# A change to a kernel

A Trainium2 kernel in raw Bass for eight cores. Each change is traced through the code before it is run; then its result is given, and at the end why.

## The inputs

From the reference program:

~~~python
kernel_name = 'mk_sandwich_d1_jaxref_1024_7beb0c'
def setup_inputs(seed: int = 0):
    np.random.seed(seed)
    _w = jnp.asarray
    def _L0_attn_setup():
        import jax, jax.numpy as jnp
        import numpy as np
        NUM_HEADS = 16
        HEAD_DIM = 64
        DIM = NUM_HEADS * HEAD_DIM
        SCALE = HEAD_DIM ** (-0.25)
        key = jax.random.key(seed)
        ks = jax.random.split(key, 6)
        B, L = (2, 2048)
        s = DIM ** (-0.5)
        return {'x': jax.random.normal(ks[0], (B, L, DIM), dtype=jnp.float32), 'Wq': jax.random.normal(ks[1], (DIM, DIM), dtype=jnp.float32) * s, 'Wk': jax.random.normal(ks[2], (DIM, DIM), dtype=jnp.float32) * s, 'Wv': jax.random.normal(ks[3], (DIM, DIM), dtype=jnp.float32) * s, 'Wo': jax.random.normal(ks[4], (DIM, DIM), dtype=jnp.float32) * s, 'bo': jnp.zeros((DIM,), dtype=jnp.float32)}
    _L0_attn_in = _L0_attn_setup()
    def _L0_ffn_setup():
        import jax, jax.numpy as jnp
        import numpy as np
        D_IN, D_HID = (1024, 4096)
        def _ternary(key, shape):
            return jax.random.randint(key, shape, -1, 2).astype(jnp.float32)
        def _tlin(x, w, s):
            return jnp.einsum('bsi,oi->bso', x, w) * s
        key = jax.random.key(seed)
        ks = jax.random.split(key, 12)
        inv = lambda fan: 1.0 / np.sqrt(fan).astype(np.float32)
        return {'x': jax.random.normal(ks[0], (4, 2048, D_IN), dtype=jnp.float32), 'w1_w': _ternary(ks[1], (D_HID, D_IN)), 'w1_s': jax.random.uniform(ks[2], (D_HID,), dtype=jnp.float32) * inv(D_IN), 'w2_w': _ternary(ks[3], (D_HID, D_IN)), 'w2_s': jax.random.uniform(ks[4], (D_HID,), dtype=jnp.float32) * inv(D_IN), 'h1_w': _ternary(ks[5], (D_HID, D_HID)), 'h1_s': jax.random.uniform(ks[6], (D_HID,), dtype=jnp.float32) * inv(D_HID), 'h2_w': _ternary(ks[7], (D_HID, D_HID)), 'h2_s': jax.random.uniform(ks[8], (D_HID,), dtype=jnp.float32) * inv(D_HID), 'w3_w': _ternary(ks[9], (D_IN, D_HID)), 'w3_s': jax.random.uniform(ks[10], (D_IN,), dtype=jnp.float32) * inv(D_HID)}
    _L0_ffn_in = _L0_ffn_setup()
    _d = {
        "L0_attn_x": _L0_attn_in["x"],
        "L0_attn_Wq": _L0_attn_in["Wq"],
        "L0_attn_Wk": _L0_attn_in["Wk"],
        "L0_attn_Wv": _L0_attn_in["Wv"],
        "L0_attn_Wo": _L0_attn_in["Wo"],
        "L0_attn_bo": _L0_attn_in["bo"],
        "L0_ffn_w1_w": _L0_ffn_in["w1_w"],
        "L0_ffn_w1_s": _L0_ffn_in["w1_s"],
        "L0_ffn_w2_w": _L0_ffn_in["w2_w"],
        "L0_ffn_w2_s": _L0_ffn_in["w2_s"],
        "L0_ffn_h1_w": _L0_ffn_in["h1_w"],
        "L0_ffn_h1_s": _L0_ffn_in["h1_s"],
        "L0_ffn_h2_w": _L0_ffn_in["h2_w"],
        "L0_ffn_h2_s": _L0_ffn_in["h2_s"],
        "L0_ffn_w3_w": _L0_ffn_in["w3_w"],
        "L0_ffn_w3_s": _L0_ffn_in["w3_s"],
    }
    _x0 = _d["L0_attn_x"]
    _d["L0_attn_x"] = jax.random.normal(jax.random.fold_in(jax.random.key(seed), 1), (8, 4096, 1024), dtype=_x0.dtype)
    del _x0
    return _d
~~~

## The kernel

This version passes the check below. Parts that the changes do not touch are left out, as marked.

~~~python
import contextlib
import numpy as np
import concourse.bass as bass
import concourse.mybir as mybir
from concourse.bass_utils import run_bass_kernel_spmd
F32 = mybir.dt.float32
BF16 = mybir.dt.bfloat16
I32 = mybir.dt.int32
AF = mybir.ActivationFunctionType
ALU = mybir.AluOpType
EPS = 1e-5
T, D, HID, NHP = 4096, 1024, 4096, 8
DC = D // 128
HC = HID // 128
NU = T // 128
NB = T // 512
NP = NB * NHP
BPP = 16
NK = NP * BPP
NSLOT = 5
def make_order():
    base = []
    def group(key, n):
        base.append(("mm", key, n))
    def point(*what):
        base.append(("at",) + what)
    for u in range(4):
        base.append(("T", u))
    for g in range(NB):
        todo = [("K", 0, g)] + [("V", 0, 4 * g + i) for i in range(4)]
        if g == 0:
            todo.append(("Q", 0, 0))
        for i, key in enumerate(todo):
            group(key, DC)
            if g + 1 < NB and i < 4:
                base.append(("T", 4 * (g + 1) + i))
    late = [("Q", hp, g) for g in (2, 3, 4) for hp in range(NHP)]
    early = [("Q", hp, g) for g in (1, 5, 6, 7) for hp in range(NHP)]
    for key in [("K", 1, g) for g in range(6)]:
        group(key, DC)
    for hp in range(NHP):
        point("pair", hp)
        todo = []
        if hp < NHP - 1:
            todo += [("K", hp + 1, g) for g in range(0 if hp else 6, NB)] + [("Q", hp + 1, 0)]
        if hp < 3:
            todo += [("V", 1, c) for c in range(11 * hp, min(11 * hp + 11, NU))]
        else:
            n = 4 if hp < NHP - 1 else 16
            todo += early[4 * (hp - 3):4 * (hp - 3) + n]
        for key in todo:
            group(key, DC)
    for key in late[:8]:
        group(key, DC)
    late = late[8:]
    for b in range(NB + 1):
        def between(i):
            if b:
                group(("W", b - 1, i // 4, i % 4), HC)
            else:
                for key in late[2 * i:2 * i + 2]:
                    group(key, DC)
        if b < NB:
            point("z", b)
            for t in range(4):
                group(("Z", b, 0, t), NHP)
            for t in range(4):
                group(("Z", b, 1, t), NHP)
                if t:
                    point("res", b, t - 1)
            between(0)
            point("res", b, 3)
            point("ln2", b, 0)
            between(1)
            point("ln2", b, 1)
            group(("X", b, 0), 1)
            between(2)
            point("ln2", b, 2)
            group(("X", b, 1), 1)
            between(3)
            point("ln2", b, 3)
            group(("X", b, 2), 1)
            between(4)
            group(("X", b, 3), 1)
            between(5)
            between(6)
            between(7)
        else:
            for i in range(8):
                between(i)
            break
        if b:
            point("ln3", b - 1)
        for s in range(HC // 4 + 1):
            if s < HC // 4:
                for i in range(4):
                    group(("U", b, 4 * s + i), DC)
                    if b and s == 1:
                        point("fin", b - 1, i)
            if s:
                for i in range(4):
                    group(("G", b, 4 * s - 4 + i), DC)
        for s in range(2):
            for oc in range(HC):
                group(("H", b, s, oc), HC)
    point("ln3", NB - 1)
    for t in range(4):
        point("fin", NB - 1, t)
    z_at, pair_at, p = {}, [], 0
    for it in base:
        if it[0] == "mm":
            p += it[2]
        elif it[:2] == ("at", "z"):
            z_at[it[2]] = p
        elif it[:2] == ("at", "pair"):
            pair_at.append(p)
    fall = []
    lead, gap = 8, 10
    for b in range(NB):
        end = z_at[b] - lead * gap - 16
        if b == 0:
            to = pair_at[1:] + [end]
            for hp in range(NHP):
                fall += [pair_at[hp] + i * (to[hp] - pair_at[hp]) // BPP for i in range(BPP)]
        else:
            fall += [start + i * gap for i in range(lead)]
            first = start + lead * gap
            n = NHP * BPP - lead
            fall += [first + i * (end - first) // n for i in range(n)]
        start = end
    for i in range(lead):
        fall.append(start + i * gap)
    order, p, k = [], 0, 0
    due, after = [], []
    def bursts():
        nonlocal k
        while k < len(fall) and fall[k] <= p:
            order.append(("B", k))
            for a in after:
                if a[1] < 2:
                    order.append(("at", "recip", a[0], a[1]))
                else:
                    order.append(("at", "scale", a[0]))
                a[1] += 1
            after[:] = [a for a in after if a[1] < 3]
            if k >= BPP and k % BPP == 3:
                due.append(k // BPP - 1)
            k += 1
    for it in base:
        if it[0] != "mm":
            order.append(it)
            continue
        for i in due:
            order.append(("mm", ("N", i), 0, 1))
            after.append([i, 0])
        due.clear()
        lo = 0
        for j in range(it[2]):
            n = len(order)
            if k < len(fall) and fall[k] <= p:
                if j > lo:
                    order.append(("mm", it[1], lo, j))
                    lo = j
                bursts()
            p += 1
        order.append(("mm", it[1], lo, it[2]))
    assert k == len(fall) and not due and not after
    return order
GROUP_LEN = {"K": DC, "Q": DC, "V": DC, "Z": NHP, "X": 1, "N": 1, "U": DC, "G": DC,
             "H": HC, "W": HC}
def build_program():
    ORDER = make_order()
    FX, EVN, kq, KQ = {}, {}, 0, {}
    n_act = n_dve = 0
    for it in ORDER:
        if it[0] == "mm" and it[3] == GROUP_LEN[it[1][0]]:
            key = it[1]
            FX[key] = len(FX)
            if key[0] in "KQV":
                n_act += 1
                EVN[key] = n_act
                if key[0] in "KQ":
                    KQ[key] = kq
                    kq += 1
            else:
                n_dve += 1
                EVN[key] = n_dve
    BY_FX = {i: key for key, i in FX.items()}
    WB = {}
    for what in ([("wo", i) for i in range(2)]
                 + [(w, s) for s in range(HC // 4) for w in ("w1", "w2")]
                 + [(w, oc) for w in ("h1", "h2") for oc in range(HC)]
                 + [("w3", i) for i in range(8)]):
        WB[what] = len(WB)
    USES = {}
    SLABS = []
    def slab_of(key, j):
        kind = key[0]
        if kind == "Z":
            return key[1], "wo", key[2]
        if kind == "U":
            return key[1], "w1", key[2] // 4
        if kind == "G":
            return key[1], "w2", key[2] // 4
        if kind == "H":
            return key[1], ("h1", "h2")[key[2]], key[3]
        return key[1], "w3", key[2] * 4 + j // 8
    for it in ORDER:
        if it[0] == "mm" and it[1][0] in "ZUGHW":
            for j in range(it[2], it[3]):
                use = slab_of(it[1], j)
                if use not in USES:
                    USES[use] = len(SLABS)
                    SLABS.append(None)
                SLABS[USES[use]] = (use[1:], it[1], j)
    nc = bass.Bass("TRN2", target_bir_lowering=False)
    x_h = nc.dram_tensor("x", [T, D], F32, kind="ExternalInput").ap()
    wk_h = nc.dram_tensor("Wk", [128, NHP * D], F32, kind="ExternalInput").ap()
    wq_h = nc.dram_tensor("Wq", [128, NHP * D], F32, kind="ExternalInput").ap()
    wv_h = nc.dram_tensor("Wv", [2, 128, DC * 512], F32, kind="ExternalInput").ap()
    bo_h = nc.dram_tensor("bo", [D], F32, kind="ExternalInput").ap()
    w_h = {"wo": nc.dram_tensor("Wo", [2, 128, 4096], F32, kind="ExternalInput").ap()}
    for nm, n in (("w1", HC // 4), ("w2", HC // 4), ("h1", HC), ("h2", HC), ("w3", 8)):
        w_h[nm] = nc.dram_tensor(nm + "w", [n, 128, 4096], F32, kind="ExternalInput").ap()
    scl_h = {nm: nc.dram_tensor(nm + "s", [128, HC], F32, kind="ExternalInput").ap()
             for nm in ("w1", "w2", "h1", "h2")}
    w3s_h = nc.dram_tensor("w3s", [D], F32, kind="ExternalInput").ap()
    out_h = nc.dram_tensor("out", [T, D], F32, kind="ExternalOutput").ap()
    k_s = nc.dram_tensor("k_s", [NHP, 128, T], BF16, kind="Internal").ap()
    q_s = nc.dram_tensor("q_s", [NHP, 128, T], BF16, kind="Internal").ap()
    v_s = nc.dram_tensor("v_s", [NHP, 128, T], BF16, kind="Internal").ap()
    y_s = nc.dram_tensor("y_s", [T, D], F32, kind="Internal").ap()
    wb_s = nc.dram_tensor("wb_s", [len(WB), 128, 4096], BF16, kind="Internal").ap()
    with contextlib.ExitStack() as top:
        top.enter_context(nc.allow_low_precision(reason="bf16 matmul operand staging"))
        base = (nc.sbuf_base + 31) // 32 * 32
        top.enter_context(nc.sbuf_tensor("arena", [128, 207 * 512], BF16))
        def at(name, cols, dt, kb):
            return nc.alloc_sbuf_tensor_at(name, [128, cols], dt, offset=base + int(kb * 1024))
        def sem(name):
            return top.enter_context(nc.semaphore(name))
# ... lines 242 to 247 left out
        oS, rs = at("oS", 512, F32, 54), at("rs", 512, F32, 56)
        oT = at("oT", NHP * 512, BF16, 58)
        lnT = at("lnT", DC * 512, BF16, 66)
        HBa = at("HBa", HC * 512, BF16, 74)
        HBb = at("HBb", HC * 512, BF16, 106)
        ftm = at("ftm", 4 * D, F32, 106)
        zb = [at(f"zb{t}", D, F32, 122 + 4 * t) for t in range(4)]
        tmpg = [at(f"tmpg{i}", 2048, F32, 122 + 8 * i) for i in range(2)]
        slab = [at(f"slab{i}", 4096, BF16, 138 + 8 * i) for i in range(NSLOT)]
        stmp = [at(f"stmp{i}", 2048, BF16, 178 + 4 * i) for i in range(2)]
        htmp = [at(f"htmp{i}", 1024, F32, 178 + 4 * i) for i in range(2)]
        xy = [at(f"xy{i}", D, F32, 186 + 4 * i) for i in range(2)]
        bo_sb, s3b = at("bo_sb", D, F32, 194), at("s3b", D, F32, 198)
        lnT1 = [at(f"lnT1_{g}", DC * 512, BF16, 74 + 8 * g) for g in range(NB)]
        wk, wq = at("wk", NHP * D, BF16, 138), at("wq", NHP * D, BF16, 162)
        wv = at("wv", DC * 512, BF16, 154)
        xr = [xy[0], xy[1], at("xr2", D, F32, 24), at("xr3", D, F32, 28)]
        l2tm = [at("l2tm0", D, BF16, 178), at("l2tm1", D, BF16, 180)]
# ... lines 266 to 276 left out
        bst3 = at("bst3", 12, F32, 204 + 3 / 16)
        mv1 = at("mv1", 8, F32, 204 + 4 / 16)
        rs1 = at("rs1", 8, F32, 204 + 5 / 16)
        mvz = at("mvz", 8, F32, 204 + 6 / 16)
        rsz = at("rsz", 8, F32, 204 + 7 / 16)
        mv2 = at("mv2", 8, F32, 204 + 8 / 16)
        rs2 = at("rs2", 8, F32, 204 + 9 / 16)
        mv3 = at("mv3", 8, F32, 204 + 10 / 16)
        rs3 = at("rs3", 8, F32, 204 + 11 / 16)
        PS = top.enter_context(nc.psum_tensor("PS", [128, 8 * 512], F32))
        def bank(i):
            return PS[:, i * 512:(i + 1) * 512]
        def bank16(i):
            return bank(i).bitcast(BF16)
        def gbank(key):
            return 6 + FX[key] % 2
        iota_done, consts_done = sem("iota_done"), sem("consts_done")
        x_ld = [sem(f"x_ld{i}") for i in range(4)]
        s1_st, s1_v, s1_a, s1_r, ln1_n = (sem("s1_st"), sem("s1_v"), sem("s1_a"), sem("s1_r"),
                                          sem("ln1_n"))
        t1_tr, t1_ev = sem("t1_tr"), sem("t1_ev")
        wk_ld = [sem("wk_ld0"), sem("wk_ld")]
        wq_ld = [sem("wq_ld0"), sem("wq_ld")]
        wv_ld = sem("wv_ld")
        cast = [sem(f"cast{i}") for i in range(4)]
        slab_ld = [sem(f"slab_ld{i}") for i in range(NSLOT)]
        g_mm, a_ev, d_ev, w_free = sem("g_mm"), sem("a_ev"), sem("d_ev"), sem("w_free")
        kst_st = [sem(f"kst_st{i}") for i in range(4)]
        vst_st = [sem(f"vst_st{i}") for i in range(2)]
        kv_ld = [sem(f"kv_ld{i}") for i in range(2)]
        s_mm, p_exp, p_sum, o_done, os_ev = (sem("s_mm"), sem("p_exp"), sem("p_sum"),
                                             sem("o_done"), sem("os_ev"))
        os_c = sem("os_c")
        hi_ev, lo_s, lo_ev, rs_r, o_norm = (sem("hi_ev"), sem("lo_s"), sem("lo_ev"),
                                            sem("rs_r"), sem("o_norm"))
        xy_ld = [sem(f"xy_ld{i}") for i in range(2)]
        xy_use = sem("xy_use")
        c_ld = sem("c_ld")
        z_st, z_v, z_a, z_r, z_n = (sem("z_st"), sem("z_v"), sem("z_a"), sem("z_r"), sem("z_n"))
        l2_st, l2_v, l2_a, l2_r, l2_n = (sem("l2_st"), sem("l2_v"), sem("l2_a"), sem("l2_r"),
                                         sem("l2_n"))
        l3_st, l3_v, l3_a, l3_r, l3_n = (sem("l3_st"), sem("l3_v"), sem("l3_a"), sem("l3_r"),
                                         sem("l3_n"))
        y_st = [sem(f"y_st{t}") for t in range(4)]
        silu_ev, gelu_ev, out_st = sem("silu_ev"), sem("gelu_ev"), sem("out_st")
        def drained(key):
            return (a_ev if key[0] in "KQV" else d_ev), EVN[key]
        def done(key):
            return g_mm, FX[key] + 1
        def ends(it):
            return it[0] == "mm" and it[3] == GROUP_LEN[it[1][0]]
        def released(n):
            what, key, j = SLABS[n]
            if key[0] == "W" and j % 32 != 31:
                return w_free, key[1] * 6 + key[2] * 3 + j // 8 + 1
            return done(key)
        def x_use(b, t):
            return 8 * b - 4 + t if b else t
        def f_use(b, t):
            return (8 * b + 8 if b < NB - 1 else 8 * NB - 4) + t
        def sync_prog(e):
            for nm in ("w1", "w2", "h1", "h2"):
# ... lines 339 to 341 left out
            def load_pair(i):
                b, hp = divmod(i, NHP)
                if b == 0:
                    for r in range(2):
                        e.wait_ge(vst_st[r], 16 * 4 * (hp // 4 + 1))
                last = max(KQ["Q", hp, b], KQ["K", hp, NB - 1])
                for r in range(4):
                    e.wait_ge(kst_st[r], 16 * len(range(r, last + 1, 4)))
                if i >= 2:
                    e.wait_ge(o_done, i - 1)
                e.dma_start(kT[i % 2][:, :], k_s[hp]).then_inc(kv_ld[i % 2], 16)
                e.dma_start(qT[i % 2][:, :], q_s[hp][:, b * 512:(b + 1) * 512]) \
                    .then_inc(kv_ld[i % 2], 16)
                e.dma_start(vt[i % 2][:, :], v_s[hp]).then_inc(kv_ld[i % 2], 16)
            def load_x(b, t):
                m = x_use(b, t)
                u = 4 * b + t
                if m >= 2:
                    e.wait_ge(xy_use, m - 1)
                e.dma_start(xy[m % 2][:, :], x_h[u * 128:(u + 1) * 128, :]) \
                    .then_inc(xy_ld[m % 2], 16)
            def load_y(b, t):
                m = f_use(b, t)
                u = 4 * b + t
                e.wait_ge(y_st[t], 16 * (b + 1))
                e.wait_ge(xy_use, m - 1)
                e.dma_start(xy[m % 2][:, :], y_s[u * 128:(u + 1) * 128, :]) \
                    .then_inc(xy_ld[m % 2], 16)
            for it in ORDER:
                if it[0] == "T":
                    u = it[1] + 4
                    if u < NU:
                        e.wait_ge(ln1_n, u - 3)
                        e.dma_start(xr[u % 4][:, :], x_h[u * 128:(u + 1) * 128, :]) \
                            .then_inc(x_ld[u % 4], 16)
                    if u == NU + 3:
                        e.dma_start(bo_sb[:, :], bo_h[None, :].to_broadcast([128, D])) \
                            .then_inc(c_ld, 16)
                        e.dma_start(s3b[:, :], w3s_h[None, :].to_broadcast([128, D])) \
                            .then_inc(c_ld, 16)
                elif it[0] == "B":
                    i, s = divmod(it[1], BPP)
                    if i + 1 < NP and s == (13 if i + 1 < NHP else 1):
                        load_pair(i + 1)
                elif it[0] == "mm" and ends(it):
                    key = it[1]
                    if key[0] in "KQ":
                        dst = (k_s if key[0] == "K" else q_s)[key[1]]
                        r = KQ[key] % 4
                        e.wait_ge(*drained(key))
                        e.dma_start(dst[:, key[2] * 512:(key[2] + 1) * 512], kst[r][:, :]) \
                            .then_inc(kst_st[r], 16)
                        if key == ("K", 1, 0):
                            load_pair(0)
                    elif key[0] == "V" and key[2] % 4 == 3:
                        half, c = key[1:]
                        e.wait_ge(*drained(key))
                        e.dma_start(
                            v_s[4 * half:4 * half + 4].rearrange("n p c -> p n c")
                            [:, :, (c - 3) * 128:(c + 1) * 128],
                            vst[c // 4 % 2][:, :].rearrange("p (n c) -> p n c", n=4)) \
                            .then_inc(vst_st[c // 4 % 2], 16)
                    elif key[0] == "Z" and key[2:] == (0, 0):
                        load_x(key[1], 0)
                        load_x(key[1], 1)
                    elif key[0] == "W" and key[2:] == (1, 1):
                        load_y(key[1], 0)
                        load_y(key[1], 1)
                elif it[:2] == ("at", "res"):
                    b, t = it[2:]
                    u = 4 * b + t
# ... lines 413 to 416 left out
                elif it[:2] == ("at", "fin"):
                    b, t = it[2:]
                    u = 4 * b + t
                    e.wait_ge(xy_use, f_use(b, t) + 1)
                    e.dma_start(out_h[u * 128:(u + 1) * 128, :], ftm[:, t * D:(t + 1) * D]) \
                        .then_inc(out_st, 16)
                    if t < 2:
                        load_y(b, t + 2)
            e.wait_ge(out_st, 16 * NU)
        def gpsimd_prog(e):
            e.iota(iden_i[:, :], [[1, 128]], base=0, channel_multiplier=-1) \
                .then_inc(iota_done, 1)
            e.wait_ge(iota_done, 1)
            e.tensor_single_scalar(ident[:, :], iden_i[:, :], 0, ALU.is_equal) \
                .then_inc(consts_done, 1)
            e.memset(ones[:, :], 1.0).then_inc(consts_done, 1)
            e.memset(cst[:, 0:1], EPS).then_inc(consts_done, 1)
            e.dma_start(wk[:, 0:D], wk_h[:, 0:D]).then_inc(wk_ld[0], 16)
            e.dma_start(wv[:, :], wv_h[0]).then_inc(wv_ld, 16)
            e.dma_start(wq[:, 0:D], wq_h[:, 0:D]).then_inc(wq_ld[0], 16)
            e.dma_start(wk[:, D:], wk_h[:, D:]).then_inc(wk_ld[1], 16)
            e.dma_start(wq[:, D:], wq_h[:, D:]).then_inc(wq_ld[1], 16)
            e.wait_ge(*done(("V", 0, NU - 1)))
            e.dma_start(wv[:, :], wv_h[1]).then_inc(wv_ld, 16)
            for what, n in WB.items():
                if n >= 4:
                    e.wait_ge(cast[n % 4], 16 * (n // 4))
                e.dma_start(wb_s[n], w_h[what[0]][what[1]]).then_inc(cast[n % 4], 16)
            for n in range(len(SLABS)):
                if n >= NSLOT:
                    e.wait_ge(*released(n - NSLOT))
                elif n < 2:
                    e.wait_ge(*done(("K", NHP - 1, NB - 1)))
                elif n == 2:
                    e.wait_ge(*done(("V", 1, NU - 1)))
                else:
                    e.wait_ge(*done(("Q", NHP - 1, 4)))
                m = WB[SLABS[n][0]]
                if n < len(WB):
                    e.wait_ge(cast[m % 4], 16 * (m // 4 + 1))
                e.dma_start(slab[n % NSLOT][:, :], wb_s[m]).then_inc(slab_ld[n % NSLOT], 16)
        def tensor_prog(e):
            def weights(key, j):
                n = USES[slab_of(key, j)]
                e.wait_ge(slab_ld[n % NSLOT], 16 * (n // NSLOT + 1))
                return slab[n % NSLOT]
            def group_mm(key, j):
                kind, i = key[0], FX[key]
                out = bank(6 + i % 2)
                last = GROUP_LEN[kind] - 1
                if j == 0 and i >= 2:
                    e.wait_ge(*drained(BY_FX[i - 2]))
                if kind in "KQ":
                    hp, g = key[1:]
                    if j == 0:
                        e.wait_ge(t1_ev, 4 * (g + 1))
                        e.wait_ge((wk_ld if kind == "K" else wq_ld)[min(hp, 1)], 16)
                    w = wk if kind == "K" else wq
                    lhsT = w[:, hp * D + j * 128:hp * D + (j + 1) * 128]
                    rhs = lnT1[g][:, j * 512:(j + 1) * 512]
                elif kind == "V":
                    half, c = key[1:]
                    if j == 0:
                        e.wait_ge(t1_ev, 4 * (c // 4) + 4)
                        e.wait_ge(wv_ld, 16 * (half + 1))
# ... lines 482 to 484 left out
                elif kind == "Z":
                    b, oh, t = key[1:]
                    if j == 0 and oh == 0 and t == 0:
                        e.wait_ge(o_norm, NHP * (b + 1))
                    w = weights(key, j) if j == 0 else slab[USES[slab_of(key, j)] % NSLOT]
                    lhsT = oT[:, j * 512 + t * 128:j * 512 + t * 128 + 128]
                    rhs = w[:, j * 512:(j + 1) * 512]
                elif kind in "UG":
                    b, oc = key[1:]
                    if kind == "U" and j == 0 and oc == 0:
                        e.wait_ge(*drained(("X", b, 3)))
                    w = weights(key, j) if j == 0 else slab[USES[slab_of(key, j)] % NSLOT]
                    o = (oc % 4 * DC + j) * 128
                    lhsT, rhs = w[:, o:o + 128], lnT[:, j * 512:(j + 1) * 512]
                elif kind == "H":
                    b, s, oc = key[1:]
                    if oc == 0:
                        if s == 0:
                            e.wait_ge(*drained(("G", b, j)))
                        elif j % 2 == 0:
                            e.wait_ge(gelu_ev, HC * b + j // 2 + 1)
                    w = weights(key, j) if j == 0 else slab[USES[slab_of(key, j)] % NSLOT]
                    src = (HBa, HBb)[s]
                    lhsT, rhs = w[:, j * 128:(j + 1) * 128], src[:, j * 512:(j + 1) * 512]
                elif kind == "W":
                    b, half, t = key[1:]
                    if j == 0 and half == 0 and t == 0:
                        e.wait_ge(gelu_ev, HC * (b + 1))
                    w = weights(key, j) if j % 8 == 0 else slab[USES[slab_of(key, j)] % NSLOT]
                    lhsT = HBa[:, j * 512 + t * 128:j * 512 + t * 128 + 128]
                    rhs = w[:, j % 8 * 512:j % 8 * 512 + 512]
                elif kind == "X":
                    b, t = key[1:]
                    e.wait_ge(l2_n, 4 * b + t + 1)
                    for c in range(DC):
                        tr = e.transpose(bank16(6 + i % 2)[:, c * 128:(c + 1) * 128],
                                         l2tm[t % 2][:, c * 128:(c + 1) * 128], ident[:, :])
                    tr.then_inc(g_mm, 1)
                    return
                else:
                    e.wait_ge(lo_ev, key[1] + 1)
                    for part in range(2):
                        for h in range(2):
                            mm = e.matmul(out[64 * h:64 * h + 64, :], ones[:, :],
                                          (hi, lo)[part][:, h * 512:(h + 1) * 512],
                                          start=(part == 0), stop=(part == 1))
                    mm.then_inc(g_mm, 1)
                    return
                mm = e.matmul(out, lhsT, rhs, start=(j == 0), stop=(j == last))
                if j == last:
                    mm.then_inc(g_mm, 1)
                elif kind == "W" and key[3] == 3 and j % 8 == 7:
                    mm.then_inc(w_free, 1)
            def burst(k):
                if k > NK:
# ... lines 540 to 542 left out
                if k < NK:
                    i, s = divmod(k, BPP)
                    if s == 0:
                        e.wait_ge(kv_ld[i % 2], 48 * (i // 2 + 1))
                    for c in range(2):
                        for m in range(2):
                            for h in range(2):
                                o = (2 * s + c) * 128 + 64 * m
                                mm = e.matmul(
                                    bank(2 * c + h)[64 * m:64 * m + 64, :],
                                    kT[i % 2][64 * h:64 * h + 64, o:o + 64],
                                    qT[i % 2][64 * h:64 * h + 64, :], start=True, stop=True)
                    mm.then_inc(s_mm, 1)
                if k:
                    i, s = divmod(k - 1, BPP)
                    if s == 0 and i:
                        e.wait_ge(os_ev, i)
                    for c in range(2):
                        for h in range(2):
                            for r in range(2):
                                o = (2 * s + c) * 128 + 64 * h
                                mm = e.matmul(
                                    bank(4 + r)[64 * h:64 * h + 64, :],
                                    vt[i % 2][64 * r:64 * r + 64, o:o + 64],
                                    pt[(k - 1) % 2][64 * r:64 * r + 64,
                                                    c * 1024 + h * 512:c * 1024 + h * 512 + 512],
                                    start=(s == 0 and c == 0), stop=(s == BPP - 1 and c == 1))
                    if s == BPP - 1:
                        mm.then_inc(o_done, 1)
            e.wait_ge(consts_done, 3)
            for it in ORDER:
                if it[0] == "T":
                    u = it[1]
                    e.wait_ge(ln1_n, u + 1)
                    if u >= 2:
                        e.wait_ge(t1_ev, u - 1)
                    for j in range(DC):
                        tr = e.transpose(bank16(u % 2)[:, j * 128:(j + 1) * 128],
                                         l2tm[u % 2][:, j * 128:(j + 1) * 128], ident[:, :])
                    tr.then_inc(t1_tr, 1)
                elif it[0] == "mm":
                    for j in range(it[2], it[3]):
                        group_mm(it[1], j)
                elif it[0] == "B":
                    burst(it[1])
        def scalar_prog(e):
            def rstd(var, tmp, dst, a_sem, a_val, r_sem):
                e.activation(tmp, var, AF.Ln, bias=cst[:, 0:1]).then_inc(a_sem, 1)
                e.wait_ge(a_sem, a_val)
                e.activation(dst, tmp, AF.Exp, scale=-0.5).then_inc(r_sem, 1)
            def rstd_1(u):
                k = u % 4
                e.wait_ge(s1_v, u + 1)
                if u >= 4:
                    e.wait_ge(ln1_n, u - 3)
                rstd(mv1[:, 2 * k + 1:2 * k + 2], rs1[:, 2 * k:2 * k + 1],
                     rs1[:, 2 * k + 1:2 * k + 2], s1_a, u + 1, s1_r)
            def rstd_z(b, t):
                m = 4 * b + t
                e.wait_ge(z_v, m + 1)
                if b:
                    e.wait_ge(z_n, m - 3)
                rstd(mvz[:, 2 * t + 1:2 * t + 2], rsz[:, 2 * t:2 * t + 1],
                     rsz[:, 2 * t + 1:2 * t + 2], z_a, m + 1, z_r)
            def rstd_2(b, t):
                m = 4 * b + t
                e.wait_ge(l2_v, m + 1)
                if b:
                    e.wait_ge(l2_n, m - 3)
                rstd(mv2[:, 2 * t + 1:2 * t + 2], rs2[:, 2 * t:2 * t + 1],
                     rs2[:, 2 * t + 1:2 * t + 2], l2_a, m + 1, l2_r)
            def rstd_3(b):
                e.wait_ge(l3_v, 4 * (b + 1))
                if b:
                    e.wait_ge(l3_n, 4 * b)
                rstd(mv3[:, :].rearrange("p (t k) -> p t k", k=2)[:, :, 1], rs3[:, 0:4],
                     rs3[:, 4:8], l3_a, b + 1, l3_r)
            def silu(b, s):
                m = b * (HC // 4) + s
                e.wait_ge(*drained(("U", b, 4 * s + 3)))
                if s >= 2:
                    e.wait_ge(*drained(("G", b, 4 * s - 5)))
                if b == 0 and s == 1:
                    for r in range(4):
                        e.wait_ge(kst_st[r], 16 * len(range(r, len(KQ), 4)))
                e.activation(stmp[s % 2][:, :], tmpg[s % 2][:, :], AF.Silu).then_inc(silu_ev, 1)
            def gelu(b, s, oc):
                dst = (HBb, HBa)[s]
                e.wait_ge(*drained(("H", b, s, oc)))
                if s == 0 and oc == 1 and b:
                    e.wait_ge(out_st, 16 * 4 * b)
                if s == 1 and oc == 1:
                    e.wait_ge(*done(("H", b, 0, HC - 1)))
                e.activation(dst[:, (oc - 1) * 512:(oc + 1) * 512], htmp[oc // 2 % 2][:, :],
                             AF.Gelu).then_inc(gelu_ev, 1)
            e.wait_ge(consts_done, 3)
            rstd_1(0)
            rstd_1(1)
            late = None
            n_b = sum(1 for it in ORDER if it[0] == "B")
            for it in ORDER:
                if it[0] == "T":
                    u = it[1]
# ... lines 646 to 652 left out
                elif it[0] == "B":
                    k = it[1]
                    if k < NK:
# ... lines 656 to 658 left out
                        e.activation(pt[k % 2][:, :], PS[:, 0:2048], AF.Exp,
                                     scale=0.125).then_inc(p_exp, 1)
                    if late:
                        gelu(*late)
                        late = None
                    n_b -= 1
                elif ends(it):
                    key = it[1]
                    if key[0] in "KQ":
                        m = KQ[key]
                        e.wait_ge(*done(key))
                        if m >= 4:
                            e.wait_ge(kst_st[m % 4], 16 * (m // 4))
                        e.copy(kst[m % 4][:, :], bank(gbank(key))).then_inc(a_ev, 1)
                    elif key[0] == "V":
                        half, c = key[1:]
                        m = half * 8 + c // 4
                        e.wait_ge(*done(key))
                        if m >= 2 and c % 4 == 0:
                            e.wait_ge(vst_st[m % 2], 16 * (m // 2))
                        dst = vst[m % 2][:, :].rearrange("p (n c) -> p n c", n=4) \
                            [:, :, c % 4 * 128:c % 4 * 128 + 128]
                        e.copy(dst, bank(gbank(key)).rearrange("p (n c) -> p n c", n=4)) \
                            .then_inc(a_ev, 1)
                    elif key[0] == "U" and key[2] % 4 == 3:
                        silu(key[1], key[2] // 4)
                    elif key[0] == "H" and key[3] % 2:
                        if late:
                            gelu(*late)
                        late = key[1:]
                        if n_b == 0 or key[3] == HC - 1:
                            gelu(*late)
                            late = None
                    elif key[0] == "Z" and key[2] == 1:
                        rstd_z(key[1], key[3])
                elif it[:2] == ("at", "ln2"):
                    rstd_2(*it[2:])
                elif it[:2] == ("at", "ln3"):
                    rstd_3(it[2])
        def vector_prog(e):
            def stats(bst, src, mv, st_sem, n, v_sem):
                for k in range(2):
                    e.bn_stats(bst[:, 6 * k:6 * k + 6], src[:, k * 512:(k + 1) * 512]) \
                        .then_inc(st_sem, 1)
                e.wait_ge(st_sem, 2 * n + 2)
                e.bn_aggr(mv, bst[:, :].rearrange("p (k c) -> p k c", c=6)).then_inc(v_sem, 1)
            def normalize(dst, src, mean, rstd, done):
                e.tensor_scalar(dst, src, mean, rstd, ALU.subtract, ALU.mult).then_inc(done, 1)
            def stats_1(u):
                k = u % 4
                e.wait_ge(x_ld[k], 16 * (u // 4 + 1))
                if u >= 4:
                    e.wait_ge(ln1_n, u - 3)
                if u:
                    e.wait_ge(s1_v, u)
                stats(bst1, xr[k], mv1[:, 2 * k:2 * k + 2], s1_st, u, s1_v)
            def norm_1(u):
                k = u % 4
                e.wait_ge(s1_r, u + 1)
                if u >= 2:
                    e.wait_ge(t1_tr, u - 1)
                normalize(l2tm[u % 2][:, :], xr[k][:, :], mv1[:, 2 * k:2 * k + 1],
                          rs1[:, 2 * k + 1:2 * k + 2], ln1_n)
            def sums(k, c):
                p = pt[k % 2][:, c * 1024:(c + 1) * 1024]
                a = acc[:, c * 1024:(c + 1) * 1024]
                e.wait_ge(p_exp, k + 1)
                if k % BPP == 0:
                    if k:
                        e.wait_ge(lo_ev, k // BPP)
                    e.tensor_copy(a, p).then_inc(p_sum, 1)
                else:
                    e.wait_ge(p_sum, 2 * (k - 1) + c + 1)
                    e.tensor_add(a, a, p).then_inc(p_sum, 1)
            def o_out(i):
                e.wait_ge(o_done, i + 1)
                if i:
                    e.wait_ge(o_norm, i)
                e.tensor_copy(oS[:, :], bank(4)).then_inc(os_c, 1)
                e.wait_ge(os_c, i + 1)
                e.tensor_add(oS[:, :], oS[:, :], bank(5)).then_inc(os_ev, 1)
            def sum_hi(i):
                e.wait_ge(p_sum, 2 * BPP * (i + 1))
                if i:
                    e.wait_ge(*done(("N", i - 1)))
                e.tensor_add(hi[:, :], acc[:, 0:1024], acc[:, 1024:2048]).then_inc(hi_ev, 1)
            def sum_lo(i):
                e.wait_ge(hi_ev, i + 1)
                e.tensor_sub(acc[:, 0:1024], acc[:, 0:1024], hi[:, :]).then_inc(lo_s, 1)
                e.wait_ge(lo_s, i + 1)
                e.tensor_add(lo[:, :], acc[:, 0:1024], acc[:, 1024:2048]).then_inc(lo_ev, 1)
            def drain(key):
                kind = key[0]
                src = bank(gbank(key))
                e.wait_ge(*done(key))
                if kind == "N":
                    if key[1]:
                        e.wait_ge(o_norm, key[1])
                    e.tensor_copy(rs[:, :], src).then_inc(d_ev, 1)
                elif kind == "U":
                    b, oc = key[1:]
# ... lines 760 to 834 left out
            def norm_2(b, t):
                m = 4 * b + t
                e.wait_ge(l2_r, m + 1)
                if t >= 2:
                    e.wait_ge(*done(("X", b, t - 2)))
                normalize(l2tm[t % 2][:, :], zb[t][:, :], mv2[:, 2 * t:2 * t + 1],
                          rs2[:, 2 * t + 1:2 * t + 2], l2_n)
            def finish(b, t):
                m = 4 * b + t
                n = f_use(b, t)
                f = ftm[:, t * D:(t + 1) * D]
                e.wait_ge(l3_r, b + 1)
                normalize(f, f, mv3[:, 2 * t:2 * t + 1], rs3[:, 4 + t:5 + t], l3_n)
                e.wait_ge(l3_n, m + 1)
                e.wait_ge(xy_ld[n % 2], 16 * (n // 2 + 1))
                e.tensor_add(f, f, xy[n % 2][:, :]).then_inc(xy_use, 1)
# ... lines 851 to 858 left out
            for it in ORDER:
# ... lines 860 to 889 left out
                elif it[:2] == ("at", "scale"):
# ... lines 891 to 893 left out
                    if b:
                        e.wait_ge(*done(("Z", b - 1, 1, 3)))
                    e.tensor_mul(oT[:, hp * 512:(hp + 1) * 512], oS[:, :],
                                 rs[:, :]).then_inc(o_norm, 1)
# ... lines 898 to 911 left out
def _get_program():
    if not _prog_cache:
        _prog_cache[0] = build_program()
    return _prog_cache[0]
def kernel(**inputs):
    x = np.ascontiguousarray(np.asarray(inputs["L0_attn_x"], dtype=np.float32))
    B = x.shape[0]
    assert x.shape[1:] == (T, D)
    nc = _get_program()
    def arr(k):
        return np.ascontiguousarray(np.asarray(inputs[k], dtype=np.float32))
    def slabs(k, per):
        w = arr(k)
        No, Ni = w.shape
        w = w.reshape(No // (128 * per), per, 128, Ni // 128, 128)
        return np.ascontiguousarray(w.transpose(0, 4, 1, 3, 2)).reshape(
            No // (128 * per), 128, per * Ni)
    def cols(k):
        return np.ascontiguousarray(arr(k).reshape(-1, 128).T)
    def by_cols(k, width):
        w = arr(k).reshape(D // 128, 128, D // width, width)
        return w.transpose(2, 1, 0, 3)
    def by_pair(k):
        return np.ascontiguousarray(by_cols(k, 128).transpose(1, 0, 2, 3)).reshape(128, -1)
    def halves(k):
        return np.ascontiguousarray(by_cols(k, 512)).reshape(2, 128, -1)
# ... lines 938 to 949 left out
    res = run_bass_kernel_spmd(nc, in_maps, core_ids=list(range(B)))
    return np.stack([r["out"] for r in res.results]).astype(np.float32)
~~~

## The check

Each version is built for the chip and then run in the instruction-level simulator with its race detector on. The run must end, and the outputs must be finite and agree with the reference within bounds. A version can fail by a data race, a semaphore race, a deadlock, NaN or inf, wrong values, a read of memory that it has not written, or a refusal by the build. The simulator fills memory that was never written with NaN and refuses most reads of bytes that still belong to an earlier tile.

## Change 1, to the kernel above

~~~diff
--- before.py
+++ after.py
@@ -34,8 +34,8 @@
             group(key, DC)
             if g + 1 < NB and i < 4:
                 base.append(("T", 4 * (g + 1) + i))
-    late = [("Q", hp, g) for g in (2, 3, 4) for hp in range(NHP)]
-    early = [("Q", hp, g) for g in (1, 5, 6, 7) for hp in range(NHP)]
+    late = [("Q", hp, g) for g in (2, 3, 4, 5) for hp in range(NHP)]
+    early = [("Q", hp, g) for g in (1, 6, 7) for hp in range(NHP)]
     for key in [("K", 1, g) for g in range(6)]:
         group(key, DC)
     for hp in range(NHP):
@@ -46,8 +46,8 @@
         if hp < 3:
             todo += [("V", 1, c) for c in range(11 * hp, min(11 * hp + 11, NU))]
         else:
-            n = 4 if hp < NHP - 1 else 16
-            todo += early[4 * (hp - 3):4 * (hp - 3) + n]
+            n = 2 if hp < NHP - 1 else 16
+            todo += early[2 * (hp - 3):2 * (hp - 3) + n]
         for key in todo:
             group(key, DC)
     for key in late[:8]:
@@ -58,31 +58,34 @@
             if b:
                 group(("W", b - 1, i // 4, i % 4), HC)
             else:
-                for key in late[2 * i:2 * i + 2]:
+                for key in late[3 * i:3 * i + 3]:
                     group(key, DC)
         if b < NB:
             point("z", b)
             for t in range(4):
                 group(("Z", b, 0, t), NHP)
-            for t in range(4):
-                group(("Z", b, 1, t), NHP)
-                if t:
-                    point("res", b, t - 1)
+            group(("Z", b, 1, 0), NHP)
             between(0)
+            point("res", b, 0)
+            group(("Z", b, 1, 1), NHP)
+            between(1)
+            point("ln2", b, 0)
+            point("res", b, 1)
+            group(("Z", b, 1, 2), NHP)
+            between(2)
+            group(("X", b, 0), 1)
+            point("ln2", b, 1)
+            point("res", b, 2)
+            group(("Z", b, 1, 3), NHP)
+            between(3)
+            group(("X", b, 1), 1)
+            point("ln2", b, 2)
             point("res", b, 3)
-            point("ln2", b, 0)
-            between(1)
-            point("ln2", b, 1)
-            group(("X", b, 0), 1)
-            between(2)
-            point("ln2", b, 2)
-            group(("X", b, 1), 1)
-            between(3)
+            between(4)
+            group(("X", b, 2), 1)
             point("ln2", b, 3)
-            group(("X", b, 2), 1)
-            between(4)
+            between(5)
             group(("X", b, 3), 1)
-            between(5)
             between(6)
             between(7)
         else:
@@ -106,30 +109,29 @@
     point("ln3", NB - 1)
     for t in range(4):
         point("fin", NB - 1, t)
-    z_at, pair_at, p = {}, [], 0
+    z_at, h_at, pair_at, p = {}, {}, [], 0
     for it in base:
         if it[0] == "mm":
+            if it[1][0] == "H" and it[1][2:] == (0, 0):
+                h_at[it[1][1]] = p
             p += it[2]
         elif it[:2] == ("at", "z"):
             z_at[it[2]] = p
         elif it[:2] == ("at", "pair"):
             pair_at.append(p)
     fall = []
-    lead, gap = 8, 10
+    lead = 12
     for b in range(NB):
+        gap = 16 if b else 10
         end = z_at[b] - lead * gap - 16
         if b == 0:
             to = pair_at[1:] + [end]
             for hp in range(NHP):
                 fall += [pair_at[hp] + i * (to[hp] - pair_at[hp]) // BPP for i in range(BPP)]
         else:
-            fall += [start + i * gap for i in range(lead)]
-            first = start + lead * gap
             n = NHP * BPP - lead
-            fall += [first + i * (end - first) // n for i in range(n)]
-        start = end
-    for i in range(lead):
-        fall.append(start + i * gap)
+            fall += [h_at[b - 1] + i * (end - h_at[b - 1]) // n for i in range(n)]
+        fall += [end + i * gap for i in range(lead)]
     order, p, k = [], 0, 0
     due, after = [], []
     def bursts():
@@ -213,6 +215,17 @@
                     USES[use] = len(SLABS)
                     SLABS.append(None)
                 SLABS[USES[use]] = (use[1:], it[1], j)
+    FIRST = {}
+    for it in ORDER:
+        if it[0] == "mm" and it[1][0] in "ZUGHW":
+            for j in range(it[2], it[3]):
+                FIRST.setdefault(USES[slab_of(it[1], j)], (it[1], j))
+    def from_input(n):
+        return SLABS[n][1][1] <= WB[SLABS[n][0]] % 3
+    def kept(n):
+        return SLABS[n][1][1] == WB[SLABS[n][0]] % 3
+    def n_kept(n):
+        return sum(kept(i) for i in range(n % NSLOT, n + 1, NSLOT))
     nc = bass.Bass("TRN2", target_bir_lowering=False)
     x_h = nc.dram_tensor("x", [T, D], F32, kind="ExternalInput").ap()
     wk_h = nc.dram_tensor("Wk", [128, NHP * D], F32, kind="ExternalInput").ap()
@@ -298,7 +311,7 @@
         wk_ld = [sem("wk_ld0"), sem("wk_ld")]
         wq_ld = [sem("wq_ld0"), sem("wq_ld")]
         wv_ld = sem("wv_ld")
-        cast = [sem(f"cast{i}") for i in range(4)]
+        slab_st = [sem(f"slab_st{i}") for i in range(NSLOT)]
         slab_ld = [sem(f"slab_ld{i}") for i in range(NSLOT)]
         g_mm, a_ev, d_ev, w_free = sem("g_mm"), sem("a_ev"), sem("d_ev"), sem("w_free")
         kst_st = [sem(f"kst_st{i}") for i in range(4)]
@@ -383,8 +396,17 @@
                     i, s = divmod(it[1], BPP)
                     if i + 1 < NP and s == (13 if i + 1 < NHP else 1):
                         load_pair(i + 1)
-                elif it[0] == "mm" and ends(it):
+                elif it[0] == "mm":
                     key = it[1]
+                    if key[0] in "ZUGHW":
+                        for j in range(it[2], it[3]):
+                            n = USES[slab_of(key, j)]
+                            if FIRST[n] == (key, j) and kept(n):
+                                e.wait_ge(slab_ld[n % NSLOT], 16 * (n // NSLOT + 1))
+                                e.dma_start(wb_s[WB[SLABS[n][0]]], slab[n % NSLOT][:, :]) \
+                                    .then_inc(slab_st[n % NSLOT], 16)
+                    if not ends(it):
+                        continue
                     if key[0] in "KQ":
                         dst = (k_s if key[0] == "K" else q_s)[key[1]]
                         r = KQ[key] % 4
@@ -438,23 +460,20 @@
             e.dma_start(wq[:, D:], wq_h[:, D:]).then_inc(wq_ld[1], 16)
             e.wait_ge(*done(("V", 0, NU - 1)))
             e.dma_start(wv[:, :], wv_h[1]).then_inc(wv_ld, 16)
-            for what, n in WB.items():
-                if n >= 4:
-                    e.wait_ge(cast[n % 4], 16 * (n // 4))
-                e.dma_start(wb_s[n], w_h[what[0]][what[1]]).then_inc(cast[n % 4], 16)
             for n in range(len(SLABS)):
                 if n >= NSLOT:
                     e.wait_ge(*released(n - NSLOT))
+                    if kept(n - NSLOT):
+                        e.wait_ge(slab_st[n % NSLOT], 16 * n_kept(n - NSLOT))
                 elif n < 2:
                     e.wait_ge(*done(("K", NHP - 1, NB - 1)))
                 elif n == 2:
                     e.wait_ge(*done(("V", 1, NU - 1)))
                 else:
-                    e.wait_ge(*done(("Q", NHP - 1, 4)))
-                m = WB[SLABS[n][0]]
-                if n < len(WB):
-                    e.wait_ge(cast[m % 4], 16 * (m // 4 + 1))
-                e.dma_start(slab[n % NSLOT][:, :], wb_s[m]).then_inc(slab_ld[n % NSLOT], 16)
+                    e.wait_ge(*done(("Q", NHP - 1, 5)))
+                what = SLABS[n][0]
+                src = w_h[what[0]][what[1]] if from_input(n) else wb_s[WB[what]]
+                e.dma_start(slab[n % NSLOT][:, :], src).then_inc(slab_ld[n % NSLOT], 16)
         def tensor_prog(e):
             def weights(key, j):
                 n = USES[slab_of(key, j)]
~~~

### Trace

1. The hunks, in order.
 - `late`/`early`: Q block 5 moves from `early` to `late`, giving 32 late and 24 early groups.
 - `n = 2 if hp < NHP - 1 else 16`: each of pairs 3 to 6 gets two early groups in place of four.
 - `between`: three late groups per call.
 - Block head: Z(b,1,t), W(b-1), X, `res` and `ln2` interleave differently; banks 6/7, zb, l2tm and the `wo`/`w3` slabs are touched.
 - `h_at`, `lead = 12`, `gap`: burst positions change.
 - `FIRST`, `from_input`, `kept`, `n_kept`: new host tables.
 - `cast` is replaced by `slab_st`, one per slot.
 - sync: stores kept slabs to `wb_s`.
 - gpsimd: the cast loop goes; slabs load from `w_h` or from `wb_s`.

2. Are all Q groups still issued once? For hp 3..6 the slices are early[0:2], [2:4], [4:6], [6:8]; hp 7 takes early[8:24]. That is 24 = 3*8. Late: `late[:8]`, then 24 left, with between(0..7) taking 3 each. The last is Q(7,5), and gpsimd now waits `done(("Q", NHP - 1, 5))` before slab 3 overlays `wq` (162 to 178 KiB). The counts agree.

3. What do two early groups do to the span of a pair? In pair hp >= 1, `todo` holds eight K(hp+1, 0..7), then Q(hp+1, 0), then the extras.
 - hp 1: 9 + 11 V groups = 20 groups, 160 matmuls.
 - hp 2: 9 + 10 V groups (22..31) = 19 groups, 152 matmuls.
 - hp 3 before the change: 9 + 4 = 13 groups, 104 matmuls.
 - hp 3 after it: 9 + 2 = 11 groups, 88 matmuls.
 So `pair_at[4] - pair_at[3]` is 88. The N groups are put straight into `order` and do not advance p.

4. Where does burst s=13 of pair 3 fall? The unchanged line is `fall += [pair_at[hp] + i * (to[hp] - pair_at[hp]) // BPP for i in range(BPP)]`. With 88 this gives offset 13*88//16 = 1144//16 = 71. Before, 13*104//16 = 84. K(4,0..7) take offsets 0..63 and Q(4,0) takes 64..71, so the old burst came well after Q(4,0) and the new one lands on its last matmul.

5. On which side of that matmul? In the order loop the burst test precedes `p += 1`. For Q(4,0), j=0 tests p at offset 64 and j=7 tests p at offset 71. Burst s=12 is at 12*88//16 = 66, which cuts the group at j=2 and sets lo=2. At j=7, `fall[k] <= p` holds for k = 3*16+13 = 61, so the items appended are ("mm", Q(4,0), 2, 7), then ("B", 61), then ("mm", Q(4,0), 7, 8). The bursts before it were issued as they fell due, so k is 61 there. The burst precedes the item for which `ends(it)` is true.

6. Does sync depend on that order? At ("B", 61), i=3 and s=13; `i + 1 < NHP` selects 13, so sync calls `load_pair(4)`. There b=0 and hp=4, and `last = max(KQ["Q", hp, b], KQ["K", hp, NB - 1])`. Q(4,0) follows K(4,7), so `last` is KQ of Q(4,0). The loop waits `kst_st[r]` for `16 * len(range(r, last + 1, 4))`; for r = last % 4 the length includes `last` itself.

7. Who makes that increment? `kst_st[r]` is incremented by the store `e.dma_start(dst[:, key[2] * 512:(key[2] + 1) * 512], kst[r][:, :])`, which sync issues at the ending item of Q(4,0). That item follows ("B", 61) in ORDER, and sync walks ORDER in one instruction stream. Sync therefore waits on the completion of a DMA that stands later in its own stream. The Trainium skill's DMA page states that any semaphore wait happens on the issuing sequencer before dispatch, so the blocked stream cannot reach that store.

8. Could another store lift the same semaphore? The next store on residue r is for KQ `last + 4`, also later on sync, and stores up to `last - 4` leave the count exactly 16 short. The left-out lines of sync_prog stand ahead of the loop and in the `res` branch, not in the K/Q branch. The wait is never met.

9. What do the other engines do? Tensor and scalar can finish Q(4,0) and run on until pair 4 waits `kv_ld[0]` for 48*3 = 144. The third load on that parity is load_pair(4), never issued, so tensor stops at the first burst of pair 4. Pairs 4 to 6 repeat the span of 88 and the same inversion for loads 5, 6 and 7. Pairs 0 to 2 are longer: hp 2 has burst 13 at 13*152//16 = 123, past 72.

10. Is the slab store ordered? A kept slab is read by sync after `slab_ld` reaches its full count, and gpsimd waits `slab_st` at 16*n_kept before refilling the slot. A later `wb_s` read follows that wait in gpsimd's stream, so the store has landed. `from_input` covers blocks up to WB % 3 and `wb_s` serves the rest, so no unwritten row is read.

11. Is the f32 to bf16 load legal? It is issued from gpsimd, and the DMA page ties casts to SWDGE, so it is.

12. Do five slots suffice at the new block head? Slabs wo0, wo1, w3_0..3 are numbers n..n+5. Number n+5 reuses wo0's slot after Z(b,0,3); n+6 (w3_4) needs Z(b,1,3), which stands before between(4). No cycle arises there.

13. Residual order in the new block head depends on partly left-out vector lines and stays open. It comes after block 0's attention loads, so it is not met before step 7. The first slab load also waits for K(7,7), which tensor never reaches once stopped at pair 4.

14. Weighing: the self-wait on sync at load_pair(4) follows from integer arithmetic and holds on every schedule, ahead of all slab traffic. The forecast is a hang: sync blocked on `kst_st`, tensor on `kv_ld`.

Verdict before the run: it deadlocks (chance of passing: 3 in 100).

### Result

The version deadlocked.

~~~text
DeadlockException: Deadlock detected!
simulate(): machine quiescent with 5 timeline(s) still parked — deadlock:
  Core 0: SP waits for an instruction of its own.
  Core 0: SP is stuck at I-350 (EventSemaphore, just after kernel.py:414): kst_st0 (Sem132) is 176 and must be >= 192. SP I-359 (DMACopy, kernel.py:414) would add 16, but comes 9 instructions after this wait, on the same engine; 20 more instructions would add to it.
  Core 0: DVE is stuck at I-50381 (EventSemaphore, just before kernel.py:756): o_done (Sem143) is 3 and must be >= 4. PE I-5676 (Matmult, kernel.py:583) would add 1, but comes 16 instructions after I-5660, where PE is stuck; 60 more instructions would add to it.
  Core 0: PL is stuck at I-1485 (EventSemaphore, just before kernel.py:476): g_mm (Sem128) is 114 and must be >= 147. PE I-5705 (Matmult, kernel.py:552) would add 1, but comes 45 instructions after I-5660, where PE is stuck; 1325 more instructions would add to it.
  Core 0: ACT is stuck at I-62225 (EventSemaphore, just before kernel.py:678): s_mm (Sem140) is 64 and must be >= 65. PE I-5668 (Matmult, kernel.py:570) would add 1, but comes 8 instructions after I-5660, where PE is stuck; 959 more instructions would add to it.
  Core 0: PE is stuck at I-5660 (EventSemaphore, just before kernel.py:570): kv_ld0 (Sem138) is 96 and must be >= 144. SP I-355 (DMACopy, kernel.py:365) would add 16, but comes 5 instructions after I-350, where SP is stuck; 89 more instructions would add to it.
~~~

## Trying a fix

Steps 4 to 7 found it: SP waits at I-350 for kst_st0 to reach 192, while it stands at 176, and its own later store I-359 adds the missing 16. The load must follow Q(hp+1,0); s=14 falls at 14*88//16=77, past 72, and keeps two early groups.

~~~diff
--- before.py
+++ after.py
@@ -395,5 +395,5 @@
                 elif it[0] == "B":
                     i, s = divmod(it[1], BPP)
-                    if i + 1 < NP and s == (13 if i + 1 < NHP else 1):
+                    if i + 1 < NP and s == (14 if i + 1 < NHP else 1):
                         load_pair(i + 1)
                 elif it[0] == "mm":
~~~

Spans 112, 160, 152 and four of 88 put burst 14 after the next pair's Q group, so every store that load_pair counts is already issued, and the load still precedes the next pair's first burst. No buffer or count moves. The open risk is a hidden second fault in the new block head, where the residual and ln2 lines are left out; the printed waits and slab slots fit its order. Chance of passing: 82 in 100.

The patched version passed the check.

The run confirms that loading at burst 14 removes the self-wait; the patched version was not run on a chip. The patch cures the fault: the store of the next pair's Q group now precedes `load_pair` on sync. It gives up one burst of head start for loads 1 to 7, though 1 to 3 had room. By the same arithmetic, three early groups in each of pairs 3 to 6 would also remove the self-wait (13*96//16 = 78), at the cost of part of the change; that version was not run.

## Why change 1 failed

The rule is that a wait on an in-order stream can be met only by an increment issued earlier on that stream or by another engine. It comes from sync walking ORDER in one pass. Before change 1 nothing enforced it here: the trigger `s == 13` was protected only by the longer span, which put the burst at 84, after Q(4,0).

A chip would hang too (not run): the DMA page says semaphore waits happen on the issuing sequencer before dispatch, so the store is never issued.

The trace in hindsight. The forecast of the trace was right. Steps 3 to 8 decided it and hold for pair 3, and the message bears out the 144 of step 9.

Recounting finds one phrase too wide: step 3's "pair hp >= 1" holds for pairs 1 to 6 only, since `if hp < NHP - 1` gives pair 7 no K or Q(hp+1, 0) group. Nothing rests on it.

Step 13 left the residual order open because of left-out vector lines. The patched version has the same block head and slab code and passed, which supports steps 10 to 13 for the simulator only. The repeated inversion for loads 5, 6 and 7 was not reached in the failing run; the arithmetic supports it. The passing run showed no second fault.

To carry over. When a change shortens the work between scheduled points, recompute where each trigger falls and check that no semaphore wait it makes on an in-order queue needs an increment that is issued later on that same queue.
